# A change to a kernel

A Trainium2 kernel in raw Bass. Each change is traced through the code before it is run; then its result is given, and at the end why.

## The inputs

From the reference program:

~~~python
kernel_name = 'mk_conv_preact_d4_conv_nchw8_r4_adc212'
~~~

The reference program's inputs, by name, type and shape:

~~~text
x: float32 [2, 8, 256, 256]
L0_conv_w1: float32 [8, 256, 1024]
L0_conv_b1: float32 [8, 1024]
L0_conv_w2: float32 [8, 1024, 256]
L0_conv_b2: float32 [8, 256]
L1_conv_weight: float32 [8, 8, 3, 3]
L1_conv_bias: float32 [8]
L2_conv_w1: float32 [8, 256, 1024]
L2_conv_b1: float32 [8, 1024]
L2_conv_w2: float32 [8, 1024, 256]
L2_conv_b2: float32 [8, 256]
L3_conv_w1: float32 [8, 256, 1024]
L3_conv_b1: float32 [8, 1024]
L3_conv_w2: float32 [8, 1024, 256]
L3_conv_b2: float32 [8, 256]
~~~

## The kernel

This version passes the check below.

~~~python
from contextlib import ExitStack
import concourse.bass as bass
import concourse.mybir as mybir
F32 = mybir.dt.float32
F32R = mybir.dt.float32r
ALU = mybir.AluOpType
ACT = mybir.ActivationFunctionType
AX = mybir.AxisListType
B, C, N, D, H = 2, 8, 256, 256, 1024
PART = 128
DC = D // PART
NC = N // PART
TOK = B * N
HT = H // PART
NPAIR = C // 2
LAYERS = 3
EXPERTS = LAYERS * C
BCOLS = C * HT + C * DC
GN_EPS = 1e-5
RING = 4
KS = 3
ROWS = PART // C
OUTR = ROWS - (KS - 1)
NBLK = -(-D // OUTR)
LASTROW = D + 2 - ROWS
NP = N + 2
TILES = -(-NBLK // 2)
CRING = 3
DP = D + 2
BOTH = tuple(range(B))
CROSSED = (C - 2, C - 1, C, C + 1)
PASSES = ([(E, BOTH) for E in range(C - 2)]
          + [(E, (b,)) for pair in (CROSSED[0:2], CROSSED[2:4]) for b in range(B) for E in pair]
          + [(E, BOTH) for E in range(C + 2, EXPERTS)])
UNITS = HT * len(PASSES)
def pass_of(E, b):
    return next(p for p, (e, bs) in enumerate(PASSES) if e == E and b in bs)
def first_pass(E):
    return pass_of(E, 0)
def last_pass(E):
    return pass_of(E, B - 1)
def unit(p, t):
    return HT * p + t
def halved(p):
    return len(PASSES[p][1]) == 1
def width(p):
    return N * len(PASSES[p][1])
SPLITS = [(p, b) for p, (E, bs) in enumerate(PASSES) for b in bs]
def split_no(p, b):
    return SPLITS.index((p, b))
def evicted_by(p):
    return DC * (p + 1)
P6, P7, P8, P9, P10, P11, P12, P13 = (pass_of(E, b) for pair in (CROSSED[0:2], CROSSED[2:4])
                                      for b in range(B) for E in pair)
def split_steps():
    at = {}
    for p, b in SPLITS[2:]:
        if p in (P6, P7):
            at[unit(p - 1, 2)] = (p, b)
        elif p == P8:
            at[unit(P6, 5)] = (p, b)
        elif p == P9:
            at[unit(P7, 5)] = (p, b)
        elif p == P11:
            at[unit(P10, 4)] = (p, b)
        elif p == P13:
            at[unit(P12, 4)] = (p, b)
        elif p not in (P10, P12):
            at[unit(p - 1, 2 + 2 * b)] = (p, b)
    return at
def weight_steps():
    at = {}
    for E in range(1, EXPERTS):
        p = first_pass(E) - 1
        steps = [unit(p, t) for t in range(HT)]
        if E == C:
            steps = [unit(P9, t) for t in (4, 5, 6, 7)] + [unit(P10, t) for t in (0, 1, 2, 3)]
        elif E == C + 1:
            steps = [unit(P10, t) for t in (4, 5, 6, 7)] + [unit(P11, t) for t in (1, 3, 5, 7)]
        for k, u in enumerate(steps):
            at.setdefault(u, []).append((E, k))
    return at
SPLIT_AT = split_steps()
WEIGHTS_AT = weight_steps()
EARLY = 6
CONV_AT = {unit(P8, 7): (0,), unit(P9, 0): (1, 2, 3), unit(P9, 1): (4, 5), unit(P9, 3): (6, 7, 8), unit(P9, 4): (9,),
           unit(P10, 7): (10,), unit(P11, 0): (11, 12, 13), unit(P11, 1): (14, 15), unit(P11, 3): (16, 17, 18),
           unit(P11, 4): (19,)}
FIRST_TILES = {min(u for u in CONV_AT if CONV_AT[u][0] // TILES == b) - 1: b * TILES for b in range(B)}
def usual(p):
    return dict(sums=unit(p, 0), aggregate=unit(p, 1), mean=unit(p, 3), variance=unit(p, 5), eps=unit(p, 6),
                scale=unit(p, 7))
JOBS = [
    (0, BOTH, -1, {}),
    (2, BOTH, -1, dict(sums=4, aggregate=5, mean=7, variance=8, eps=8, scale=9)),
    (4, BOTH, -1, usual(2)),
    (0, BOTH, 0, usual(3)),
    (6, BOTH, -1, usual(4)),
    (2, BOTH, 0, usual(5)),
    (4, BOTH, 0, usual(P7)),
    (6, (0,), 0, dict(early=unit(P7, 6), sums=unit(P8, 2), aggregate=unit(P8, 2), mean=unit(P8, 3),
                      variance=unit(P8, 4), eps=unit(P8, 5), scale=unit(P8, 5))),
    (0, (0,), 0.5, dict(sums=unit(P9, 7), aggregate=unit(P9, 7), mean=unit(P9, 7), variance=unit(P9, 7),
                        eps=unit(P9, 7), scale=unit(P9, 7))),
    (6, (1,), 0, dict(early=unit(P10, 0), sums=unit(P10, 2), aggregate=unit(P10, 2), mean=unit(P10, 3),
                      variance=unit(P10, 4), eps=unit(P10, 5), scale=unit(P10, 5))),
    (0, (1,), 0.5, dict(sums=unit(P11, 7), aggregate=unit(P11, 7), mean=unit(P11, 7), variance=unit(P11, 7),
                        eps=unit(P11, 7), scale=unit(P11, 7))),
    (2, BOTH, 0.5, usual(P12)),
    (4, BOTH, 0.5, usual(pass_of(10, 0))),
    (6, BOTH, 0.5, usual(pass_of(12, 0))),
    (0, BOTH, 1, usual(pass_of(14, 0))),
    (2, BOTH, 1, usual(pass_of(16, 0))),
    (4, BOTH, 1, usual(pass_of(18, 0))),
    (6, BOTH, 1, usual(pass_of(20, 0))),
]
NJOBS = len(JOBS)
CONV_JOBS = {b: [J for J, (e, bs, of, _) in enumerate(JOBS) if of == 0 and b in bs] for b in range(B)}
LAST_CONV_JOB = {b: max(CONV_JOBS[b]) for b in range(B)}
def jobs_at(stage, u):
    return [J for J, job in enumerate(JOBS) if job[3].get(stage) == u]
def job_of(E, b):
    f, e = divmod(E, C)
    of = (-1, 0.5, 1)[f]
    return next(J for J, job in enumerate(JOBS) if job[2] == of and job[0] == e - e % 2 and b in job[1])
def weighed(J):
    return sum(len(job[1]) for job in JOBS[:J])
def rows_back(k):
    d, end = OUTR * k, min(OUTR * (k + 1), D)
    j = d - LASTROW + 1 if k == NBLK - 1 else 1
    parts = []
    while d < end:
        c = d // PART
        n = min(end, (c + 1) * PART) - d
        parts.append((j, n, c, d % PART))
        d, j = d + n, j + n
    return parts
PIECES_BACK = sum(len(rows_back(k)) for k in range(NBLK))
def blocks(q):
    b, i = divmod(q, TILES)
    return b, slice(2 * i, min(2 * i + 2, NBLK))
def tile_width(q):
    b, own = blocks(q)
    return own.stop - own.start
def build(nc, x, w1, b1, w2, b2, cw, cb, out):
    x1_dram = nc.dram_tensor("x1_scratch", (C, DP, TOK), F32, kind="Internal").ap()
    with ExitStack() as ctx:
        def sb(name, shape, dt=F32, where=ctx):
            return where.enter_context(nc.sbuf_tensor(name, shape, dt))
        def bank(name):
            return ctx.enter_context(nc.psum_tensor(name, [PART, 512], F32))
        def sem(name):
            return ctx.enter_context(nc.semaphore(name))
        XT = sb("XT", [PART, DC, B, C, N])
        W1raw = sb("W1raw", [PART, DC, H])
        W2raw = sb("W2raw", [PART, HT, D])
        W1h = sb("W1h", [PART, 2, DC, H], F32R)
        W1l = sb("W1l", [PART, 2, DC, H], F32R)
        W2h = sb("W2h", [PART, 2, HT, D], F32R)
        W2l = sb("W2l", [PART, 2, HT, D], F32R)
        Xh = sb("Xh", [PART, 2, DC, B, N], F32R)
        with ExitStack() as use:
            XN = sb("XN", [PART, 2, DC, B, N], F32, use)
        Xl = sb("Xl", [PART, 2, DC, B, N], F32R)
        ident = sb("ident", [PART, PART])
        ones_mean = sb("ones_mean", [PART, PART])
        half = sb("half", [PART, B])
        gelu_table = sb("gelu_table", [PART, B])
        bias_rows = sb("bias_rows", [BCOLS, LAYERS, PART])
        BT = sb("BT", [PART, LAYERS * BCOLS])
        BN = sb("BN", [PART, 2, B, 2, 6])
        MV = sb("MV", [PART, B, 2])
        MEAN = sb("MEAN", [PART, B])
        DM = sb("DM", [PART, B])
        Q = sb("Q", [PART, B])
        VE = sb("VE", [PART, B])
        RS = sb("RS", [PART, B])
        ST = sb("ST", [PART, NJOBS, 2 * B])
        CST = sb("CST", [PART, 2 * B])
        conv_rep = sb("conv_rep", [PART, C, KS * KS])
        conv_out = sb("conv_out", [PART, C * KS * KS])
        member = sb("member", [PART, NPAIR, 2, ROWS])
        group = sb("group", [PART, NPAIR])
        of_group = sb("of_group", [PART, NPAIR, 2])
        conv_bias = sb("conv_bias", [PART, 1])
        conv_mean = sb("conv_mean", [PART, 1])
        conv_abs = sb("conv_abs", [PART, C * KS * KS])
        conv_sum = sb("conv_sum", [PART, 1])
        conv_neg = sb("conv_neg", [PART, C, KS * KS])
        conv_sign = sb("conv_sign", [PART, C, KS * KS])
        diag = sb("diag", [PART, KS, C, ROWS])
        mask = sb("mask", [PART, KS, ROWS])
        band_tap = sb("band_tap", [PART, KS, ROWS, C])
        band_sum = sb("band_sum", [PART, ROWS, C])
        BAND = sb("BAND", [PART, KS, ROWS, C], F32R)
        with ExitStack() as use:
            CN = sb("CN", [PART, CRING, 2, NP], F32, use)
        Cl = sb("Cl", [PART, CRING, 2, NP], F32R)
        Ch = sb("Ch", [PART, CRING, 2, NP], F32R)
        with ExitStack() as use:
            NAT = sb("NAT", [PART, NPAIR, B, 2, NC, D], F32, use)
        with ExitStack() as use:
            XFIN = sb("XFIN", [PART, 2, DC, B, N], F32, use)
            OUTT = sb("OUTT", [PART, B, NC, D], F32, use)
        XC = sb("XC", [PART, B, NBLK, NP])
        with ExitStack() as use:
            HR = sb("HR", [PART, RING, TOK], F32, use)
        Hl = sb("Hl", [PART, RING, TOK], F32R)
        Hh = sb("Hh", [PART, RING, TOK], F32R)
        G1 = [bank(f"G1_{i}") for i in range(2)]
        ACC = [[bank(f"ACC_{i}_{m}") for m in range(DC)] for i in range(2)]
        STAT = bank("STAT")
        TR = bank("TR")
        ROT = [ACC[1][0], ACC[1][1], ACC[0][0], ACC[0][1]]
        x_first = [sem(f"x_first{i}") for i in range(2 * B)]
        x_in = [sem(f"x_in{g}") for g in range(1, NPAIR)]
        w1_in, w2_in, bias_in, conv_in = sem("w1_in"), sem("w2_in"), sem("bias_in"), sem("conv_in")
        consts, diag_zero = sem("consts"), sem("diag_zero")
        in_tr, in_evac_act, in_evac_dve = sem("in_tr"), sem("in_evac_act"), sem("in_evac_dve")
        bias_tr, bias_t = sem("bias_tr"), sem("bias_t")
        bn_done, mv_done, mean_mm, dm_done = sem("bn_done"), sem("mv_done"), sem("mean_mm"), sem("dm_done")
        q_done, var_mm, ve_done, rs_done, st_done = (sem("q_done"), sem("var_mm"), sem("ve_done"), sem("rs_done"),
                                                     sem("st_done"))
        whi, wlo = sem("whi"), sem("wlo")
        xn_done, xhi, xlo = sem("xn_done"), sem("xhi"), sem("xlo")
        g1_done, gelu_done, hhi, hlo, g2_done = (sem("g1_done"), sem("gelu_done"), sem("hhi"), sem("hlo"),
                                                 sem("g2_done"))
        evicted = sem("evicted")
        prep = sem("prep")
        x1_out, xc_in = sem("x1_out"), sem("xc_in")
        x1_last = [[sem(f"x1_last{e}{b}") for b in range(B)] for e in range(2)]
        xc_last = [sem(f"xc_last{b}") for b in range(B)]
        cst_done, pads = sem("cst_done"), sem("pads")
        cn_done, chi, clo, conv_mm, cbiased, cadded = (sem("cn_done"), sem("chi"), sem("clo"), sem("conv_mm"),
                                                       sem("cbiased"), sem("cadded"))
        x2_in = [sem(f"x2_in{b}") for b in range(B)]
        out_tr, out_evac = sem("out_tr"), sem("out_evac")
        out_st = [sem(f"out_st{b}") for b in range(B)]
        block = ctx.enter_context(nc.Block())
        def wait(eng, s, value):
            if value > 0:
                eng.wait_ge(s, value)
        def acc(p, m):
            return ACC[p % 2][m][:, 0:width(p)]
        def conv_bank(q):
            return (ACC[1 if q % TILES < EARLY else 0] + [TR])[q % TILES % CRING]
        def bank_of(i):
            return ROT[i] if i < 4 else ROT[i % 2] if i < 8 else TR
        def evacuated(i):
            return (in_evac_dve, i // 2 - 2) if i % 2 == 0 else (in_evac_act, i // 2 + 3)
        def same_slot(p):
            E, bs = PASSES[p]
            return [pass_of(E - 2, b) for b in bs] if E >= 2 else []
        @block.sync
        def _(sp):
            def load_x(g):
                for b in range(B):
                    sp.dma_start(NAT[:, g, b], x[b, 2 * g:2 * g + 2].rearrange("e (c p) d -> p e c d", p=PART)
                                 ).then_inc(x_in[g - 1], 16)
            def load_w1(E):
                f, e = divmod(E, C)
                wait(sp, wlo, 8 * E - 4)
                sp.dma_start(W1raw[:], w1[f][e].rearrange("(c p) h -> p c h", p=PART)).then_inc(w1_in, 16)
            def load_w2(E):
                f, e = divmod(E, C)
                wait(sp, wlo, 8 * E)
                sp.dma_start(W2raw[:], w2[f][e].rearrange("(t p) d -> p t d", p=PART)).then_inc(w2_in, 16)
            for i in range(2 * B):
                e, b = divmod(i, B)
                sp.dma_start(NAT[:, 0, b, e], x[b, e].rearrange("(c p) d -> p c d", p=PART)).then_inc(x_first[i], 16)
            load_w1(0)
            for f in range(LAYERS):
                sp.dma_start(bias_rows[0:C * HT, f, :], b1[f].rearrange("e (t p) -> (e t) p", p=PART)
                             ).then_inc(bias_in, 16)
                sp.dma_start(bias_rows[C * HT:BCOLS, f, :], b2[f].rearrange("e (c p) -> (e c) p", p=PART)
                             ).then_inc(bias_in, 16)
            load_w2(0)
            load_x(1)
            load_w1(1)
            for i in range(C):
                sp.dma_start(conv_rep[i:PART:C], cw[:, i].rearrange("o a b -> o (a b)").unsqueeze(0)
                             .broadcast_to([ROWS, C, KS * KS])).then_inc(conv_in, 16)
            sp.dma_start(conv_out[:], cw.rearrange("o i a b -> o (i a b)").unsqueeze(0)
                         .broadcast_to([ROWS, C, C * KS * KS])).then_inc(conv_in, 16)
            sp.dma_start(conv_bias[:], cb.unsqueeze(0).unsqueeze(2).broadcast_to([ROWS, C, 1])
                         ).then_inc(conv_in, 16)
            load_x(2)
            load_w2(1)
            load_x(3)
            def store_x1(e, bs, done):
                sp.wait_ge(evicted, evicted_by(pass_of(e, bs[-1])))
                cols = slice(bs[0] * N, (bs[-1] + 1) * N)
                rows = x1_dram[e, :, cols].rearrange("r (b n) -> r b n", n=N)
                for i, b in enumerate(bs):
                    sp.dma_start(rows[1:D + 1, i].rearrange("(c p) n -> p c n", p=PART), XT[:, :, b, e]
                                 ).then_inc(done, 16)
                sp.dma_start(rows[0:1], XT[0:1, 0, bs[0]:bs[-1] + 1, e]).then_inc(done, 16)
                sp.dma_start(rows[D + 1:DP], XT[PART - 1:PART, DC - 1, bs[0]:bs[-1] + 1, e]).then_inc(done, 16)
            def load_xc(e, bs, stored, value, done):
                if e == 0:
                    sp.wait_ge(in_tr, B * C)
                sp.wait_ge(stored, value)
                all_rows = slice(e, PART, C)
                written, further = slice(e, OUTR * C, C), slice(OUTR * C + e, PART, C)
                last = NBLK - 1
                for b in bs:
                    rows = x1_dram[e, :, b * N:(b + 1) * N]
                    sp.dma_start(XC[written, b, 0:last, 1:N + 1],
                                 rows[0:OUTR * last].rearrange("(k j) n -> j k n", j=OUTR)).then_inc(done, 16)
                    sp.dma_start(XC[further, b, 0:last - 1, 1:N + 1],
                                 rows[OUTR:OUTR * last].rearrange("(k j) n -> j k n", j=OUTR)[0:KS - 1]
                                 ).then_inc(done, 16)
                    sp.dma_start(XC[further, b, last - 1, 1:N + 1], rows[OUTR * last:OUTR * last + KS - 1]
                                 ).then_inc(done, 16)
                    sp.dma_start(XC[all_rows, b, last, 1:N + 1], rows[LASTROW:DP]).then_inc(done, 16)
            def give_back(q):
                b, own = blocks(q)
                sp.wait_ge(cadded, q + 1)
                for k in range(own.start, own.stop):
                    for j, n, c, p0 in rows_back(k):
                        sp.dma_start(XT[p0:p0 + n, c, b].rearrange("p o n -> p (o n)"),
                                     XC[j * C:(j + n) * C, b, k, 1:N + 1]).then_inc(x2_in[b], 16)
            for E in range(2, C + 1):
                if E >= 3:
                    store_x1(E - 3, BOTH, x1_out)
                load_w1(E)
                if E >= 3:
                    load_xc(E - 3, BOTH, x1_out, 64 * (E - 2), xc_in)
                load_w2(E)
            for e in (C - 2, C - 1):
                store_x1(e, (0,), x1_last[e - C + 2][0])
                load_xc(e, (0,), x1_last[e - C + 2][0], 48, xc_last[0])
            for q in range(TILES):
                give_back(q)
            store_x1(C - 2, (1,), x1_last[0][1])
            load_xc(C - 2, (1,), x1_last[0][1], 48, xc_last[1])
            load_w1(C + 1)
            store_x1(C - 1, (1,), x1_last[1][1])
            load_xc(C - 1, (1,), x1_last[1][1], 48, xc_last[1])
            load_w2(C + 1)
            for q in range(TILES, B * TILES):
                give_back(q)
            for E in range(C + 2, 2 * C):
                load_w1(E)
                load_w2(E)
            def store_out(e, b, n):
                sp.wait_ge(out_evac, 2 * n - 1 + b)
                sp.dma_start(out[b, e].rearrange("(c p) d -> p c d", p=PART), OUTT[:, b]).then_inc(out_st[b], 16)
            for e in range(C):
                load_w1(2 * C + e)
                if e >= 3:
                    store_out(e - 3, 0, e - 2)
                load_w2(2 * C + e)
                if e >= 3:
                    store_out(e - 3, 1, e - 2)
            for e in range(C - 3, C):
                for b in range(B):
                    store_out(e, b, e + 1)
            for b in range(B):
                sp.wait_ge(out_st[b], 16 * C)
        @block.gpsimd
        def _(pool):
            nc.gpsimd.memset(ident[:], 0.0).then_inc(diag_zero, 1)
            nc.gpsimd.memset(ones_mean[:], 1.0 / PART).then_inc(consts, 1)
            nc.gpsimd.memset(half[:], -0.5).then_inc(consts, 1)
            nc.gpsimd.memset(diag[:], 0.0).then_inc(diag_zero, 1)
            nc.gpsimd.memset(member[:], 0.0).then_inc(diag_zero, 1)
            pool.wait_ge(diag_zero, 1)
            nc.gpsimd.affine_select(out=ident[:], in_=ident[:], compare_op=ALU.not_equal, fill=1.0, base=0,
                                    pattern=[[-1, PART]], channel_multiplier=1).then_inc(consts, 1)
            pool.wait_ge(diag_zero, 3)
            for kw in range(KS):
                nc.gpsimd.affine_select(out=diag[:, kw], in_=diag[:, kw], compare_op=ALU.not_equal, fill=1.0,
                                        base=C * (1 - kw), pattern=[[-1, C], [-C, ROWS]], channel_multiplier=1
                                        ).then_inc(consts, 1)
            nc.gpsimd.affine_select(out=member[:], in_=member[:], compare_op=ALU.not_equal, fill=1.0, base=0,
                                    pattern=[[-2, NPAIR], [-1, 2], [-C, ROWS]], channel_multiplier=1
                                    ).then_inc(consts, 1)
            def rstd(J):
                bs = JOBS[J][1]
                own = slice(bs[0], bs[-1] + 1)
                pool.wait_ge(ve_done, J + 1)
                nc.gpsimd.tensor_tensor(RS[:, own], VE[:, own], half[:, own], ALU.pow).then_inc(rs_done, 1)
            def double_edges(b):
                pool.wait_ge(xc_in, 16 * 8 * (C - 2))
                pool.wait_ge(xc_last[b], 16 * 8)
                nc.gpsimd.tensor_copy(XC[:, b, :, 0:1], XC[:, b, :, 1:2]).then_inc(pads, 1)
                nc.gpsimd.tensor_copy(XC[:, b, :, NP - 1:NP], XC[:, b, :, N:N + 1]).then_inc(pads, 1)
                pool.wait_ge(pads, 2 + 2 * b)
            def normalise_tile(q):
                b, own = blocks(q)
                wait(pool, conv_mm, q - CRING + 1)
                nc.gpsimd.tensor_scalar(CN[:, q % CRING, 0:tile_width(q)], XC[:, b, own], CST[:, b:b + 1],
                                        CST[:, B + b:B + b + 1], ALU.mult, ALU.add).then_inc(cn_done, 1)
            for J in range(NJOBS):
                rstd(J)
                for b in range(B):
                    if J == LAST_CONV_JOB[b]:
                        double_edges(b)
                        pool.wait_ge(cst_done, 2 + 2 * b)
                        for q in range(b * TILES, (b + 1) * TILES):
                            normalise_tile(q)
        @block.scalar
        def _(act):
            def x_evac(i):
                e, b = divmod(i, B)
                act.wait_ge(in_tr, i + 1)
                if i < 4:
                    act.wait_ge(bn_done, i + 1)
                src = bank_of(i)
                nc.scalar.activation(XT[:, :, b, e], src[:].rearrange("p (c n) -> p c n", c=DC), ACT.Copy
                                     ).then_inc(in_evac_act, 1)
            def w_hi(E, k):
                par, free = E % 2, HT * (last_pass(E - 2) + 1) if E >= 2 else 0
                if k < 4:
                    act.wait_ge(w1_in, 16 * (E + 1))
                    wait(act, g1_done, free)
                    c, hh = divmod(k, 2)
                    at = slice(hh * 512, hh * 512 + 512)
                    dst, src = W1h[:, par, c, at], W1raw[:, c, at]
                else:
                    act.wait_ge(w2_in, 16 * (E + 1))
                    wait(act, g2_done, free)
                    at = slice(2 * (k - 4), 2 * (k - 4) + 2)
                    dst, src = W2h[:, par, at], W2raw[:, at]
                nc.scalar.activation(dst, src, ACT.Copy).then_inc(whi, 1)
            def x_hi(p, b):
                par = PASSES[p][0] % 2
                act.wait_ge(xn_done, split_no(p, b) + 1)
                nc.scalar.activation(Xh[:, par, :, b], XN[:, par, :, b], ACT.Copy).then_inc(xhi, 1)
            def gelu(u):
                p, t = divmod(u, HT)
                E, n = PASSES[p][0], width(p)
                f, e = divmod(E, C)
                act.wait_ge(g1_done, u + 1)
                wait(act, g2_done, u - RING + 1)
                act_of_layer = ACT.Gelu if f == LAYERS - 1 else ACT.Gelu_apprx_tanh
                col = BCOLS * f + HT * e + t
                nc.scalar.activation(HR[:, u % RING, 0:n], G1[u % 2][:, 0:n], act_of_layer,
                                     bias=BT[:, col:col + 1]).then_inc(gelu_done, 1)
                act.wait_ge(gelu_done, u + 1)
                nc.scalar.activation(Hh[:, u % RING, 0:n], HR[:, u % RING, 0:n], ACT.Copy
                                     ).then_inc(hhi, 1)
            def conv_high(q):
                b, own = blocks(q)
                w = tile_width(q)
                if q == 0:
                    act.wait_ge(prep, 5 + KS)
                act.wait_ge(cn_done, q + 1)
                nc.scalar.activation(Ch[:, q % CRING, 0:w], CN[:, q % CRING, 0:w], ACT.Copy
                                     ).then_inc(chi, 1)
                at = XC[:, b, own, 1:N + 1]
                nc.scalar.activation(at, at, ACT.Identity, bias=conv_bias[:, 0:1]).then_inc(cbiased, 1)
            def out_evac_step(E, b, src=TR):
                n = E - 2 * C
                act.wait_ge(out_tr, 2 * n + b + 1)
                wait(act, out_st[b], 16 * n)
                nc.scalar.activation(OUTT[:, b].rearrange("p c d -> p (c d)"), src[:], ACT.Copy
                                     ).then_inc(out_evac, 1)
            act.wait_ge(consts, 2)
            nc.scalar.activation(gelu_table[:], half[:], ACT.Gelu_apprx_tanh)
            for i in range(4):
                x_evac(i)
            for k in range(4):
                w_hi(0, k)
            for b in range(B):
                x_hi(0, b)
            for k in range(4, 8):
                w_hi(0, k)
            act.wait_ge(bias_t, 1)
            for u in range(UNITS):
                p, t = divmod(u, HT)
                E = PASSES[p][0]
                tiles = CONV_AT.get(u, ())
                ahead = [q for q in range(tiles[0] + 2, tiles[-1] + 3) if q // TILES == tiles[0] // TILES] if tiles else []
                for q in ahead[0:1]:
                    conv_high(q)
                gelu(u)
                for q in ahead[1:]:
                    conv_high(q)
                if u in FIRST_TILES:
                    for q in (FIRST_TILES[u], FIRST_TILES[u] + 1):
                        conv_high(q)
                if E == 0 and t in (0, 2):
                    x_evac(4 + t)
                for weight in WEIGHTS_AT.get(u, ()):
                    w_hi(*weight)
                if u in SPLIT_AT:
                    x_hi(*SPLIT_AT[u])
                if u == unit(P9, 7):
                    x_hi(P10, 0)
                if u == unit(P11, 7):
                    x_hi(P12, 1)
                if E == 1 and t % 2 == 0:
                    x_evac(8 + t)
                if E > 2 * C and t in (5, 7):
                    out_evac_step(E - 1, (t - 5) // 2)
            for b in range(B):
                out_evac_step(EXPERTS - 1, b, (TR, G1[0])[b])
        @block.vector
        def _(dve):
            def x_evac(i):
                e, b = divmod(i, B)
                dve.wait_ge(in_tr, i + 1)
                nc.vector.tensor_copy(XT[:, :, b, e], bank_of(i)[:].rearrange("p (c n) -> p c n", c=DC)
                                      ).then_inc(in_evac_dve, 1)
            def sums(J, channels=(0, 1)):
                e, bs, of, steps = JOBS[J]
                for b in bs:
                    for i in channels:
                        if of == 0:
                            dve.wait_ge(evicted, evicted_by(pass_of(e + i, b)))
                        elif of == 0.5:
                            dve.wait_ge(x2_in[b], 16 * PIECES_BACK)
                        elif of == 1:
                            dve.wait_ge(evicted, evicted_by(pass_of(C + e + i, b)))
                        nc.vector.bn_stats(BN[:, J % 2, b, i], XT[:, :, b, e + i]).then_inc(bn_done, 1)
            def aggregate(J):
                bs = JOBS[J][1]
                dve.wait_ge(bn_done, 2 * (weighed(J) + len(bs)))
                for b in bs:
                    nc.vector.bn_aggr(MV[:, b], BN[:, J % 2, b].rearrange("p i s -> p (i s)")).then_inc(mv_done, 1)
            def deviate(J):
                bs = JOBS[J][1]
                own = slice(bs[0], bs[-1] + 1)
                dve.wait_ge(mean_mm, J + 1)
                nc.vector.tensor_copy(MEAN[:, own], STAT[:, own])
                nc.vector.tensor_tensor(DM[:, own], MV[:, own, 0], STAT[:, own], ALU.subtract).then_inc(dm_done, 1)
                dve.wait_ge(dm_done, J + 1)
                for b in bs:
                    nc.vector.scalar_tensor_tensor(Q[:, b:b + 1], DM[:, b:b + 1], DM[:, b:b + 1], MV[:, b, 1:2],
                                                   ALU.mult, ALU.add).then_inc(q_done, 1)
            def add_eps(J):
                bs = JOBS[J][1]
                dve.wait_ge(var_mm, J + 1)
                nc.vector.tensor_scalar(VE[:, bs[0]:bs[-1] + 1], STAT[:, B + bs[0]:B + bs[-1] + 1], GN_EPS, None,
                                        ALU.add).then_inc(ve_done, 1)
            def scale_shift(J):
                bs = JOBS[J][1]
                own = slice(bs[0], bs[-1] + 1)
                dve.wait_ge(rs_done, J + 1)
                nc.vector.tensor_copy(ST[:, J, own], RS[:, own])
                nc.vector.scalar_tensor_tensor(ST[:, J, B + bs[0]:B + bs[-1] + 1], MEAN[:, own], -1.0, RS[:, own],
                                               ALU.mult, ALU.mult).then_inc(st_done, 1)
            def w_lo(E, k):
                par = E % 2
                dve.wait_ge(whi, 8 * E + k + 1)
                if k < 4:
                    c, hh = divmod(k, 2)
                    at = slice(hh * 512, hh * 512 + 512)
                    dst, src, high = W1l[:, par, c, at], W1raw[:, c, at], W1h[:, par, c, at]
                else:
                    at = slice(2 * (k - 4), 2 * (k - 4) + 2)
                    dst, src, high = W2l[:, par, at], W2raw[:, at], W2h[:, par, at]
                nc.vector.tensor_tensor(dst, src, high.bitcast(F32), ALU.subtract).then_inc(wlo, 1)
            def norm(p, b):
                E = PASSES[p][0]
                par, J = E % 2, job_of(E, b)
                dve.wait_ge(st_done, J + 1)
                if E >= 2:
                    dve.wait_ge(g1_done, HT * (pass_of(E - 2, b) + 1))
                nc.vector.tensor_scalar(XN[:, par, :, b], XT[:, :, b, E % C], ST[:, J, b:b + 1],
                                        ST[:, J, B + b:B + b + 1], ALU.mult, ALU.add).then_inc(xn_done, 1)
            def x_lo(p, b):
                par = PASSES[p][0] % 2
                dve.wait_ge(xhi, split_no(p, b) + 1)
                nc.vector.tensor_tensor(Xl[:, par, :, b], XN[:, par, :, b],
                                        Xh[:, par, :, b].bitcast(F32), ALU.subtract).then_inc(xlo, 1)
            def h_lo(u):
                n = width(u // HT)
                dve.wait_ge(hhi, u + 1)
                nc.vector.tensor_tensor(Hl[:, u % RING, 0:n], HR[:, u % RING, 0:n],
                                        Hh[:, u % RING, 0:n].bitcast(F32), ALU.subtract).then_inc(hlo, 1)
            def evict(p, bs=None):
                E, bs = PASSES[p][0], bs or PASSES[p][1]
                f, e = divmod(E, C)
                dve.wait_ge(g2_done, HT * (p + 1))
                if f == LAYERS - 1:
                    wait(dve, out_tr, 2 * (E - 2 * C) - 2)
                own = slice(bs[0], bs[-1] + 1)
                cols = slice(0, width(p)) if len(bs) == len(PASSES[p][1]) else slice(bs[0] * N, (bs[-1] + 1) * N)
                for m in range(DC):
                    at = XT[:, m, own, e]
                    dst = XFIN[:, E % 2, m, own] if f == LAYERS - 1 else at
                    col = BCOLS * f + C * HT + DC * e + m
                    nc.vector.scalar_tensor_tensor(dst, acc(p, m)[:, cols].rearrange("p (b n) -> p b n", n=N),
                                                   BT[:, col:col + 1], at, ALU.add, ALU.add).then_inc(evicted, 1)
            def to_partitions(b):
                dve.wait_ge(st_done, LAST_CONV_JOB[b] + 1)
                for g, J in enumerate(CONV_JOBS[b]):
                    nc.vector.tensor_scalar(of_group[:, g, :], ST[:, J, b:2 * B:B], group[:, g:g + 1], None, ALU.mult
                                            ).then_inc(cst_done, 1) if g == NPAIR - 1 else (
                        nc.vector.tensor_scalar(of_group[:, g, :], ST[:, J, b:2 * B:B], group[:, g:g + 1], None,
                                                ALU.mult))
                dve.wait_ge(cst_done, 2 * b + 1)
                nc.vector.tensor_reduce(CST[:, b:2 * B:B], of_group[:].rearrange("p g s -> p s g"), AX.X, ALU.add
                                        ).then_inc(cst_done, 1)
            def signs_and_means():
                dve.wait_ge(conv_in, 16 * (C + 2))
                dve.wait_ge(consts, 4 + KS)
                nc.vector.tensor_scalar(conv_neg[:], conv_rep[:], 0.0, None, ALU.is_lt).then_inc(prep, 1)
                nc.vector.scalar_tensor_tensor(conv_abs[:], conv_out[:], -1.0, conv_out[:], ALU.mult, ALU.max,
                                               accum_out=conv_sum[:]).then_inc(prep, 1)
                for kw in range(KS):
                    nc.vector.tensor_reduce(mask[:, kw], diag[:, kw].rearrange("p c j -> p j c"), AX.X, ALU.add
                                            ).then_inc(prep, 1)
                nc.vector.tensor_reduce(group[:], member[:].rearrange("p g i j -> p g (i j)"), AX.X, ALU.add
                                        ).then_inc(prep, 1)
                dve.wait_ge(prep, 3 + KS)
                nc.vector.scalar_tensor_tensor(conv_sign[:], conv_rep[:], 0.0, conv_neg[:], ALU.is_gt, ALU.subtract
                                               ).then_inc(prep, 1)
                nc.vector.tensor_scalar(conv_mean[:], conv_sum[:], 1.0 / (C * KS * KS), None, ALU.mult
                                        ).then_inc(prep, 1)
            def band(kh):
                before = 5 + KS + kh * (KS + 2)
                dve.wait_ge(prep, before)
                sign = conv_sign[:].rearrange("p o (a b) -> p a b o", a=KS)
                for kw in range(KS):
                    nc.vector.tensor_tensor(band_tap[:, kw],
                                            sign[:, kh, kw:kw + 1].broadcast_to([PART, ROWS, C]),
                                            mask[:, kw].unsqueeze(2).broadcast_to([PART, ROWS, C]), ALU.mult
                                            ).then_inc(prep, 1)
                dve.wait_ge(prep, before + KS)
                nc.vector.tensor_tensor(band_sum[:], band_tap[:, 0], band_tap[:, 1], ALU.add).then_inc(prep, 1)
                dve.wait_ge(prep, before + KS + 1)
                nc.vector.tensor_tensor(BAND[:, kh], band_sum[:], band_tap[:, 2], ALU.add).then_inc(prep, 1)
            def conv_low(q):
                w = tile_width(q)
                dve.wait_ge(chi, q + 1)
                nc.vector.tensor_tensor(Cl[:, q % CRING, 0:w], CN[:, q % CRING, 0:w],
                                        Ch[:, q % CRING, 0:w].bitcast(F32), ALU.subtract).then_inc(clo, 1)
            def conv_add(q):
                b, own = blocks(q)
                w = tile_width(q)
                dve.wait_ge(cbiased, q + 1)
                dve.wait_ge(conv_mm, q + 1)
                at = XC[:, b, own, 1:N + 1]
                nc.vector.scalar_tensor_tensor(at, conv_bank(q)[:, 0:w * N].rearrange("p (k n) -> p k n", k=w),
                                               conv_mean[:, 0:1], at, ALU.mult, ALU.add).then_inc(cadded, 1)
            for i in range(4):
                e, b = divmod(i, B)
                dve.wait_ge(in_tr, i + 1)
                nc.vector.bn_stats(BN[:, 0, b, e], ROT[i][:]).then_inc(bn_done, 1)
            aggregate(0)
            deviate(0)
            w_lo(0, 0)
            add_eps(0)
            w_lo(0, 1)
            scale_shift(0)
            dve.wait_ge(in_evac_act, B * 2)
            for b in range(B):
                norm(0, b)
            for b in range(B):
                w_lo(0, 2 + b)
                x_lo(0, b)
            dve.wait_ge(bias_tr, LAYERS)
            nc.vector.tensor_copy(BT[:], TR[:, 0:LAYERS * BCOLS]).then_inc(bias_t, 1)
            for k in range(4, 8):
                w_lo(0, k)
            dve.wait_ge(bias_t, 1)
            for u in range(UNITS):
                p, t = divmod(u, HT)
                E = PASSES[p][0]
                for J in jobs_at("aggregate", u):
                    if JOBS[J][3]["sums"] != u:
                        aggregate(J)
                if t == 2 and p > 0:
                    evict(p - 1)
                for J in jobs_at("sums", u):
                    if "early" in JOBS[J][3]:
                        sums(J, (1,))
                        aggregate(J)
                tiles = CONV_AT.get(u, ())
                if u - 1 in CONV_AT:
                    conv_add(CONV_AT[u - 1][-1])
                if tiles and tiles[0] % TILES < TILES - 1:
                    conv_low(tiles[0] + 1)
                h_lo(u)
                for q in tiles[1:]:
                    conv_add(q - 1)
                    if (q + 1) % TILES:
                        conv_low(q + 1)
                if E == 0 and t in (1, 3):
                    x_evac(4 + t)
                for weight in WEIGHTS_AT.get(u, ()):
                    w_lo(*weight)
                for J in range(NJOBS):
                    e, bs, of, steps = JOBS[J]
                    if steps.get("early") == u:
                        sums(J, (0,))
                    if steps.get("sums") == u and "early" not in steps:
                        if u == 4:
                            for i in (7, 8):
                                dve.wait_ge(*evacuated(i))
                        sums(J)
                        if steps["aggregate"] == u:
                            aggregate(J)
                    if steps.get("mean") == u:
                        deviate(J)
                    if steps.get("eps") == u:
                        add_eps(J)
                    if steps.get("scale") == u:
                        scale_shift(J)
                        for b in range(B):
                            if J == LAST_CONV_JOB[b]:
                                to_partitions(b)
                if u + 1 in SPLIT_AT:
                    norm(*SPLIT_AT[u + 1])
                if u in SPLIT_AT:
                    x_lo(*SPLIT_AT[u])
                if u in FIRST_TILES:
                    conv_low(FIRST_TILES[u])
                if u == unit(P9, 7):
                    norm(P10, 0)
                    x_lo(P10, 0)
                if u == unit(P11, 7):
                    norm(P12, 1)
                    x_lo(P12, 1)
                if E == 1 and t % 2 == 1:
                    x_evac(8 + t)
                if E == 1 and t == 6:
                    signs_and_means()
                if u == HT:
                    for i in (B * C - 1, B * C):
                        pass
                if E == 2 and t in (2, 4, 6):
                    band(t // 2 - 1)
            for b in range(B):
                evict(len(PASSES) - 1, (b,))
        @block.tensor
        def _(pe):
            def x_transpose(i):
                e, b = divmod(i, B)
                if i < 2 * B:
                    pe.wait_ge(x_first[i], 16)
                elif i % (2 * B) == 0:
                    pe.wait_ge(x_in[e // 2 - 1], 32)
                if i in (6, 7):
                    pe.wait_ge(*evacuated(i - 1))
                if i == 8:
                    pe.wait_ge(bias_t, 1)
                if i > 8:
                    pe.wait_ge(*evacuated(i))
                dst = bank_of(i)
                for c in range(DC):
                    for r in range(NC):
                        at = c * N + r * PART
                        ins = nc.tensor.transpose(dst[:, at:at + PART],
                                                  NAT[:, e // 2, b, e % 2, r, c * PART:(c + 1) * PART], ident[:])
                ins.then_inc(in_tr, 1)
            def stay_busy(n):
                for _ in range(n):
                    nc.tensor.matmul(G1[1][:, 0:PART], ident[:], ones_mean[:], start=True, stop=True)
            def mean_over_partitions(J):
                bs = JOBS[J][1]
                pe.wait_ge(mv_done, weighed(J) + len(bs))
                wait(pe, ve_done, J)
                nc.tensor.matmul(STAT[:, bs[0]:bs[-1] + 1], ones_mean[:], MV[:, bs[0]:bs[-1] + 1, 0], start=True,
                                 stop=True).then_inc(mean_mm, 1)
            def variance_over_partitions(J):
                bs = JOBS[J][1]
                pe.wait_ge(q_done, weighed(J) + len(bs))
                nc.tensor.matmul(STAT[:, B + bs[0]:B + bs[-1] + 1], ones_mean[:], Q[:, bs[0]:bs[-1] + 1], start=True,
                                 stop=True).then_inc(var_mm, 1)
            def g1(u):
                p, t = divmod(u, HT)
                E, bs = PASSES[p]
                par, n = E % 2, width(p)
                wait(pe, gelu_done, u - 1)
                if t == 0:
                    pe.wait_ge(xlo, split_no(p, bs[-1]) + 1)
                    pe.wait_ge(wlo, 8 * E + 4)
                col = slice(t * PART, (t + 1) * PART)
                parts = [(w, xx, c) for c in range(DC) for w, xx in ((W1l, Xh), (W1h, Xl), (W1h, Xh))]
                for i, (w, xx, c) in enumerate(parts):
                    rhs = xx[:, par, c, bs[0]:bs[-1] + 1].rearrange("p b n -> p (b n)")
                    ins = nc.tensor.matmul(G1[u % 2][:, 0:n], w[:, par, c, col], rhs,
                                           start=i == 0, stop=i == len(parts) - 1)
                ins.then_inc(g1_done, 1)
            def g2(u):
                p, t = divmod(u, HT)
                E, par, n = PASSES[p][0], PASSES[p][0] % 2, width(p)
                pe.wait_ge(hhi, u + 1)
                if t % 2 == 0:
                    pe.wait_ge(wlo, 8 * E + 5 + t // 2)
                if t == 0:
                    wait(pe, evicted, evicted_by(p - 2))
                    if p in (P9, P10, P11, P12):
                        pe.wait_ge(cadded, TILES * ((p - P9) // 2) + (EARLY if p in (P9, P11) else TILES))
                high, low = Hh[:, u % RING, 0:n], Hl[:, u % RING, 0:n]
                for m in range(DC):
                    col = slice(m * PART, (m + 1) * PART)
                    nc.tensor.matmul(acc(p, m), W2l[:, par, t, col], high, start=t == 0, stop=False)
                    nc.tensor.matmul(acc(p, m), W2h[:, par, t, col], high, start=False, stop=False)
                pe.wait_ge(hlo, u + 1)
                for m in range(DC):
                    col = slice(m * PART, (m + 1) * PART)
                    ins = nc.tensor.matmul(acc(p, m), W2h[:, par, t, col], low, start=False, stop=t == HT - 1)
                ins.then_inc(g2_done, 1)
            def conv_tile(q):
                w = tile_width(q)
                if q == 0:
                    pe.wait_ge(prep, 5 + KS + KS * (KS + 2))
                pe.wait_ge(chi, q + 1)
                wait(pe, cadded, q - CRING + 1)
                pe.wait_ge(evicted, evicted_by((P7 if q < TILES else P9) + (0 if q % TILES < EARLY else 1)))
                parts = [(xx, kh) for xx in (Ch, Cl) for kh in range(KS)]
                for i, (xx, kh) in enumerate(parts):
                    if i == KS:
                        pe.wait_ge(clo, q + 1)
                    ins = nc.tensor.matmul(conv_bank(q)[:, 0:w * N].rearrange("p (k n) -> p k n", k=w),
                                           BAND[:, kh].rearrange("p j o -> p (j o)"),
                                           xx[:, q % CRING, 0:w, kh:kh + N], start=i == 0, stop=i == len(parts) - 1)
                ins.then_inc(conv_mm, 1)
            def out_transpose(E, b, dst=TR):
                n = E - 2 * C
                pe.wait_ge(evicted, evicted_by(len(PASSES) - EXPERTS + E) + (b * DC if E == EXPERTS - 1 else 0))
                if dst is TR:
                    wait(pe, out_evac, 2 * n + b)
                for r in range(NC):
                    for c in range(DC):
                        at = r * D + c * PART
                        ins = nc.tensor.transpose(dst[:, at:at + PART], XFIN[:, E % 2, c, b, r * PART:(r + 1) * PART],
                                                  ident[:])
                ins.then_inc(out_tr, 1)
            pe.wait_ge(consts, 3)
            stay_busy(5)
            for i in range(4):
                x_transpose(i)
            stay_busy(5)
            mean_over_partitions(0)
            stay_busy(3)
            variance_over_partitions(0)
            pe.wait_ge(bias_in, 16 * 2 * LAYERS)
            for f in range(LAYERS):
                nc.tensor.transpose(TR[:, f * BCOLS:(f + 1) * BCOLS], bias_rows[:, f, :], ident[0:BCOLS, 0:BCOLS]
                                    ).then_inc(bias_tr, 1)
            stay_busy(16)
            for u in range(UNITS):
                p, t = divmod(u, HT)
                E = PASSES[p][0]
                waits_for_conv = p in (P10, P12)
                tiles = CONV_AT.get(u, ())
                if waits_for_conv and t == 0:
                    g2(u - 2)
                    g2(u - 1)
                g1(u)
                for q in tiles[0:1]:
                    conv_tile(q)
                if u >= 2 and not (waits_for_conv and t < 2):
                    g2(u - 2)
                for q in tiles[1:]:
                    conv_tile(q)
                for J in jobs_at("mean", u):
                    mean_over_partitions(J)
                for J in jobs_at("variance", u):
                    variance_over_partitions(J)
                if E == 0 and t < 4:
                    x_transpose(4 + t)
                if E == 1:
                    x_transpose(8 + t)
                if E > 2 * C and t in (4, 6):
                    out_transpose(E - 1, t // 2 - 2)
            for u in (UNITS - 2, UNITS - 1):
                g2(u)
            for b in range(B):
                out_transpose(EXPERTS - 1, b, (TR, G1[0])[b])
_INS = {"x": (B, C, N, D)}
for _l in ("L0", "L2", "L3"):
    _INS.update({f"{_l}_conv_w1": (C, D, H), f"{_l}_conv_b1": (C, H), f"{_l}_conv_w2": (C, H, D),
                 f"{_l}_conv_b2": (C, D)})
_INS.update({"L1_conv_weight": (C, C, KS, KS), "L1_conv_bias": (C,)})
def kernel(**inputs):
    import numpy as np
    import concourse.bacc as bacc
    from concourse.bass_utils import run_bass_kernel_spmd
    nc = bacc.Bacc("TRN2", target_bir_lowering=False, num_devices=1)
    arrays, t = {}, {}
    for name, shape in _INS.items():
        arrays[f"in_{name}"] = np.ascontiguousarray(inputs[name])
        t[name] = nc.dram_tensor(f"in_{name}", shape, F32, kind="ExternalInput").ap()
    out = nc.dram_tensor("out_x", (B, C, N, D), F32, kind="ExternalOutput").ap()
    layers = ("L0", "L2", "L3")
    build(nc, t["x"], *([t[f"{name}_conv_{p}"] for name in layers] for p in ("w1", "b1", "w2", "b2")),
          t["L1_conv_weight"], t["L1_conv_bias"], out)
    r = run_bass_kernel_spmd(nc, [arrays], core_ids=[0])
    return r.results[0]["out_x"]
~~~

## The check

Each version is built for the chip and then run in the instruction-level simulator with its race detector on. The run must end, and the outputs must be finite and agree with the reference within bounds. A version can fail by a data race, a semaphore race, a deadlock, NaN or inf, wrong values, a read of memory that it has not written, or a refusal by the build. The simulator fills memory that was never written with NaN and refuses most reads of bytes that still belong to an earlier tile.

## Change 1, to the kernel above

~~~diff
--- before.py
+++ after.py
@@ -82,10 +82,10 @@
     return at
 SPLIT_AT = split_steps()
 WEIGHTS_AT = weight_steps()
-EARLY = 6
+EARLY = (6, TILES)
 CONV_AT = {unit(P8, 7): (0,), unit(P9, 0): (1, 2, 3), unit(P9, 1): (4, 5), unit(P9, 3): (6, 7, 8), unit(P9, 4): (9,),
-           unit(P10, 7): (10,), unit(P11, 0): (11, 12, 13), unit(P11, 1): (14, 15), unit(P11, 3): (16, 17, 18),
-           unit(P11, 4): (19,)}
+           unit(P10, 3): (10,), unit(P10, 4): (11, 12), unit(P10, 5): (13,), unit(P10, 6): (14, 15),
+           unit(P10, 7): (16,), unit(P11, 0): (17, 18), unit(P11, 1): (19,)}
 FIRST_TILES = {min(u for u in CONV_AT if CONV_AT[u][0] // TILES == b) - 1: b * TILES for b in range(B)}
 def usual(p):
     return dict(sums=unit(p, 0), aggregate=unit(p, 1), mean=unit(p, 3), variance=unit(p, 5), eps=unit(p, 6),
@@ -243,7 +243,7 @@
         def acc(p, m):
             return ACC[p % 2][m][:, 0:width(p)]
         def conv_bank(q):
-            return (ACC[1 if q % TILES < EARLY else 0] + [TR])[q % TILES % CRING]
+            return (ACC[1 if q % TILES < EARLY[q // TILES] else 0] + [TR])[q % TILES % CRING]
         def bank_of(i):
             return ROT[i] if i < 4 else ROT[i % 2] if i < 8 else TR
         def evacuated(i):
@@ -664,15 +664,15 @@
                 for J in jobs_at("aggregate", u):
                     if JOBS[J][3]["sums"] != u:
                         aggregate(J)
-                if t == 2 and p > 0:
+                if u - 1 in CONV_AT:
+                    conv_add(CONV_AT[u - 1][-1])
+                if t == 2 and p > 0 and p not in (P10, P12):
                     evict(p - 1)
                 for J in jobs_at("sums", u):
                     if "early" in JOBS[J][3]:
                         sums(J, (1,))
                         aggregate(J)
                 tiles = CONV_AT.get(u, ())
-                if u - 1 in CONV_AT:
-                    conv_add(CONV_AT[u - 1][-1])
                 if tiles and tiles[0] % TILES < TILES - 1:
                     conv_low(tiles[0] + 1)
                 h_lo(u)
@@ -682,6 +682,8 @@
                         conv_low(q + 1)
                 if E == 0 and t in (1, 3):
                     x_evac(4 + t)
+                if u in (unit(P9, 7), unit(P11, 7)):
+                    evict(p)
                 for weight in WEIGHTS_AT.get(u, ()):
                     w_lo(*weight)
                 for J in range(NJOBS):
@@ -720,9 +722,6 @@
                     x_evac(8 + t)
                 if E == 1 and t == 6:
                     signs_and_means()
-                if u == HT:
-                    for i in (B * C - 1, B * C):
-                        pass
                 if E == 2 and t in (2, 4, 6):
                     band(t // 2 - 1)
             for b in range(B):
@@ -786,7 +785,7 @@
                 if t == 0:
                     wait(pe, evicted, evicted_by(p - 2))
                     if p in (P9, P10, P11, P12):
-                        pe.wait_ge(cadded, TILES * ((p - P9) // 2) + (EARLY if p in (P9, P11) else TILES))
+                        pe.wait_ge(cadded, TILES * ((p - P9) // 2) + (EARLY[(p - P9) // 2] if p in (P9, P11) else TILES))
                 high, low = Hh[:, u % RING, 0:n], Hl[:, u % RING, 0:n]
                 for m in range(DC):
                     col = slice(m * PART, (m + 1) * PART)
@@ -803,7 +802,7 @@
                     pe.wait_ge(prep, 5 + KS + KS * (KS + 2))
                 pe.wait_ge(chi, q + 1)
                 wait(pe, cadded, q - CRING + 1)
-                pe.wait_ge(evicted, evicted_by((P7 if q < TILES else P9) + (0 if q % TILES < EARLY else 1)))
+                pe.wait_ge(evicted, evicted_by((P7 if q < TILES else P9) + (0 if q % TILES < EARLY[q // TILES] else 1)))
                 parts = [(xx, kh) for xx in (Ch, Cl) for kh in range(KS)]
                 for i, (xx, kh) in enumerate(parts):
                     if i == KS:
~~~

### Trace

1. The diff, hunk by hunk.
 - `EARLY` becomes the tuple `(6, TILES)`. The batch 1 entries of `CONV_AT` move from P10 t=7..P11 t=4 to P10 t=3..P11 t=1. `FIRST_TILES` derives from them.
 - `conv_bank` indexes `EARLY[q // TILES]`; this selects PSUM banks ACC[1], ACC[0] or TR.
 - Vector loop: the trailing `conv_add` moves ahead of the `t == 2` evict, and that evict skips P10 and P12.
 - Vector loop: `evict(p)` is added at unit(P9,7) and unit(P11,7), before the weights and the job loop. It touches `g2_done`, `evicted`, ACC and XT.
 - Vector loop: a dead `if u == HT` block is removed.
 - Tensor `g2`: the `cadded` threshold uses the tuple.
 - Tensor `conv_tile`: the `evicted` threshold uses the tuple.

2. Constants. ROWS=16, OUTR=14, NBLK=19, TILES=10. Passes 0..5 cover both batches; then P6=(6,0), P7=(7,0), P8=(6,1), P9=(7,1), P10=(8,0), P11=(9,0), P12=(8,1), P13=(9,1). P6..P13 are passes 6..13. unit(P9,7)=79, unit(P10,0)=80, unit(P10,5)=85. TILES is defined above the new tuple, `q // TILES` is 0 or 1, and `(p - P9) // 2` is 0 for P9 and 1 for P11. No index leaves the tuple.

3. Dead block. Its body is `pass`, so no wait goes with it. Closed.

4. Does moving `conv_add` ahead of the evict stall batch 0? At u=74 (P9 t=2) the Vector queue first runs `conv_add(5)`, which waits `conv_mm` 6. The Tensor queue issues tile 5 at u=73, after g1(73), tile 4 and g2(71). Tile 5 waits chi 6, `cadded` 3, `evicted` for P7 and, part way, clo 6. `conv_low(5)` is issued at Vector u=73, in the `tiles[1:]` loop after `conv_add(3)`. None of these waits needs evict(P8), so tile 5 finishes. Then evict(P8) waits `g2_done` 72, met by g2(71). Tile 6 waits for evict(P8) only at u=75. The move is harmless here.

5. Banks for batch 1. With EARLY[1]=10 every tile of 10..19 uses ACC[1] or TR. `conv_tile` then waits `evicted_by(P9)`, so pass 9's ACC[1] must be drained first. The g2 of P11 (odd, ACC[1]) waits `cadded` 10+10=20. P10 uses ACC[0], apart from these tiles. The bank assignment is ordered by those waits.

6. The added evict at u=79. The question is whether its wait can be met from where it stands. `evict(p)` with p=9 does `dve.wait_ge(g2_done, HT * (p + 1))`, a wait for 80. The 79th and 80th increments come from g2(78) and g2(79). On the Tensor queue P10 is in `waits_for_conv`, so these are issued at u=80, t=0, by `g2(u - 2)` and `g2(u - 1)`. Before them, at u=79, the queue issues g1(79), g2(77), then `mean_over_partitions` and `variance_over_partitions` for every job with those stages at 79.

7. Which job is that? Job 8 is `(0, (0,), 0.5, ...)` with sums, aggregate, mean, variance, eps and scale all at unit(P9,7). Jobs 0..6 are BOTH, job 7 is single, so weighed(8)=15. Its mean does `pe.wait_ge(mv_done, weighed(J) + len(bs))`, which is 16. Jobs 0..7 supply 15.

8. Where does the 16th `mv_done` come from? From `aggregate(8)` on the Vector queue. The first aggregate loop skips it, as `JOBS[J][3]["sums"] != u` is false. It is not an "early" job. So it is called only in `for J in range(NJOBS)` at u=79, after `sums(J)`. The diff places `evict(p)` before that loop, on the same queue. The Trainium skill states that VectorE's queue is strict FIFO, so the aggregate cannot pass the blocked evict.

9. The cycle closes. Vector: evict(9) waits `g2_done` ≥ 80, while only g2(0)..g2(77), 78 increments, can have been issued. Tensor: job 8's mean waits `mv_done` ≥ 16, which stands at 15. The Trainium skill says that TensorE's reorder window only pulls weight loads ahead and matmuls keep program order, so g2(78) cannot overtake the mean matmul. Could another queue supply either count? `g2_done` is incremented only in `g2`, `mv_done` only in `aggregate`; job 9's aggregate is at u=82 on the same blocked queue. No.

10. Did the earlier placement avoid this? Formerly evict(9) stood at u=82, after job 8's whole chain at 79, and the Tensor queue was past its u=80 g2 calls. The diff leaves JOBS and the Tensor loop untouched, so the former order of the chain is not carried over.

11. The retimed batch 1 tiles, checked independently. `FIRST_TILES` now gives u=unit(P10,3)-1=82 for tile 10. At Vector u=82 `conv_low(10)` waits chi 11; the Scalar queue's `conv_high(10)` waits `cn_done` 11. The Pool queue issues `normalise_tile(10)` only after `rstd(9)` and `cst_done` 4, since LAST_CONV_JOB[1]=9. `rstd(9)` waits `ve_done` 10, from `add_eps(9)` at unit(P10,5)=85, and `to_partitions(1)` is called at scale=85. Both lie behind `conv_low(10)` on the Vector queue. This is a second certain cycle, reached only if the first were absent.

12. The second added evict, at unit(P11,7), has the same form as step 6: job 10's stages are all at that unit and P12 is in `waits_for_conv`. It would block likewise.

13. Weighing. No build refusal, data race or wrong value is met before u=79 on the lines traced. The first fault is the Vector/Tensor cycle at u=79, certain on every schedule, with a second cycle at u=82 behind it. The forecast is that the run stops in a deadlock: Vector on `g2_done` 80, Tensor on `mv_done` 16.

Verdict before the run: it deadlocks (chance of passing: 2 in 100).

### Result

The version deadlocked.

~~~text
DeadlockException: Deadlock detected!
simulate(): machine quiescent with 20 timeline(s) still parked — deadlock:
  core 0 I-1173: parked on SemWait { wait: SyncWait { sync_type: semaphore, id: 129, ant_name: Some("xn_done"), wait_mode: sem_ge_imm, wait_value: Some(17), wait_reg: None }, receive_overhead_ns: 8 }
  core 0 I-255: parked on SemWait { wait: SyncWait { sync_type: semaphore, id: 128, ant_name: Some("wlo"), wait_mode: sem_ge_imm, wait_value: Some(68), wait_reg: None }, receive_overhead_ns: 0 }
  core 0 I-3072: parked on SemWait { wait: SyncWait { sync_type: semaphore, id: 136, ant_name: Some("g2_done"), wait_mode: sem_ge_imm, wait_value: Some(80), wait_reg: None }, receive_overhead_ns: 7 }
[cut]
~~~

## Trying a fix

Steps 6 to 9 found it: Vector parks on `g2_done` 80 in `evict(p)`. The `xn_done` 17 line is Scalar's `x_hi(P10, 0)`; the rest is cut. Steps 12 and 11 also need mending: both evicts must follow their job chains, and job 9 must precede tile 10.

~~~diff
--- before.py
+++ after.py
@@ -103,6 +103,6 @@
     (0, (0,), 0.5, dict(sums=unit(P9, 7), aggregate=unit(P9, 7), mean=unit(P9, 7), variance=unit(P9, 7),
                         eps=unit(P9, 7), scale=unit(P9, 7))),
-    (6, (1,), 0, dict(early=unit(P10, 0), sums=unit(P10, 2), aggregate=unit(P10, 2), mean=unit(P10, 3),
-                      variance=unit(P10, 4), eps=unit(P10, 5), scale=unit(P10, 5))),
+    (6, (1,), 0, dict(early=unit(P10, 0), sums=unit(P10, 1), aggregate=unit(P10, 1), mean=unit(P10, 1),
+                      variance=unit(P10, 1), eps=unit(P10, 1), scale=unit(P10, 1))),
     (0, (1,), 0.5, dict(sums=unit(P11, 7), aggregate=unit(P11, 7), mean=unit(P11, 7), variance=unit(P11, 7),
                         eps=unit(P11, 7), scale=unit(P11, 7))),
@@ -683,6 +683,4 @@
                 if E == 0 and t in (1, 3):
                     x_evac(4 + t)
-                if u in (unit(P9, 7), unit(P11, 7)):
-                    evict(p)
                 for weight in WEIGHTS_AT.get(u, ()):
                     w_lo(*weight)
@@ -716,7 +714,9 @@
                     norm(P10, 0)
                     x_lo(P10, 0)
+                    evict(p)
                 if u == unit(P11, 7):
                     norm(P12, 1)
                     x_lo(P12, 1)
+                    evict(p)
                 if E == 1 and t % 2 == 1:
                     x_evac(8 + t)
~~~

The evicts now follow the aggregates that Tensor needs before its last two `g2` calls. Job 9 ends at u=81, before Scalar's `conv_high(10)` at u=82. That matters because `w_lo(8, 6)` at u=82 waits for a `w_hi` queued behind that call. Counts keep their job order, and tiles 10 to 19 trace through to `cadded` 20. The remaining risk is a missed cycle or race among the retimed tiles. Chance of passing: 88 in 100.

The patched version passed the check.

The patched version passes in the simulator; it was not run on a chip. The patch cures the fault and keeps the retimed tiles. No run tested the job 9 hunk or either moved evict alone. "both evicts must follow their job chains" is too strong: with the second evict behind unit 95's `w_lo(9, 7)`, which `g2(94)` waits for, Tensor could instead issue the mean and variance of jobs 8 and 10 after its two early `g2` calls and before the `g1` that follows them. Given up are the evicts' place ahead of those chains and job 9's spread over units.

## Why change 1 failed

The deciding rule comes from the code's waits and the Trainium skill's PSUM page: VectorE is strict FIFO, and matmuls keep program order. The kernel before the change was protected because `evict(p - 1)` drained P9 only at unit 82. By then job 8's whole chain at unit 79 and the two early `g2` calls at unit 80 needed nothing from behind it. A chip, bound by the same orders, would hang too; not run.

The trace in hindsight. The forecast was right. Steps 6 to 9 decided it, and their counts recompute. One step is false: step 4 puts `conv_low(5)` "in the `tiles[1:]` loop after `conv_add(3)`". At unit 73 the tiles are (4, 5), so it comes from `conv_low(tiles[0] + 1)`, before `h_lo`; the loop there issues `conv_add(4)` and `conv_low(6)`. Its conclusion stands. The second cycle of step 11 holds on the printed lines (not run), though Vector would park before `conv_low(10)`: `w_lo(8, 6)`, earlier in unit 82, waits for a `w_hi` queued behind Scalar's `conv_high(10)`. The patched version lacks it: job 9's stages from sums to scale stand at `unit(P10, 1)`, one unit before `conv_low(10)`. Step 12's repeat is likewise real, not run, and cured by the second moved evict. The first result settles only the first block; its printed lines show the wait for `g2_done` 80, while Tensor's wait for `mv_done` 16 is read from the code.

To carry over. When a wait is moved earlier on an in-order queue, list what the other queue issues before the awaited increment, and check that none of it waits, directly or through a third queue, for work now behind the moved wait.
